# A change to a kernel

A Trainium2 kernel in raw Bass. Each change is traced through the code before it is run; then its result is given, and at the end why.

## The inputs

From the reference program:

~~~python
kernel_name = 'mk_cond_resid_d4_seqx_r8_055f47'
~~~

The reference program's inputs, by name, type and shape:

~~~text
x: float32 [8, 128, 512]
itok_B_2_6: int32 [8]
itok_B_1_7: int32 [8]
itok_B_0_23: int32 [8]
itok_Bx16_0_63: int32 [8, 16]
itok_B_207_1644: int32 [8]
L0_cond_W_gate: float32 [1376, 512]
L0_cond_W_up: float32 [1376, 512]
L0_cond_W_down: float32 [512, 1376]
L0_cond_A_gate: float32 [1, 16, 16, 512]
L0_cond_B_gate: float32 [1, 16, 1376, 16]
L0_cond_A_up: float32 [1, 16, 16, 512]
L0_cond_B_up: float32 [1, 16, 1376, 16]
L0_cond_A_down: float32 [1, 16, 16, 1376]
L0_cond_B_down: float32 [1, 16, 512, 16]
L1_cond_weight: float32 [512, 512]
L1_cond_bias: float32 [512]
L1_cond_lora_a_weights: float32 [8, 16, 512]
L1_cond_lora_b_weights: float32 [8, 512, 16]
L1_cond_scaling_factors: float32 [8]
L2_cond_W: float32 [512, 512]
L2_cond_b: float32 [512]
L2_cond_lora_As: float32 [32, 512, 16]
L2_cond_lora_Bs: float32 [32, 16, 512]
L3_cond_Wq: float32 [4096, 512]
L3_cond_Wk: float32 [1024, 512]
L3_cond_Wv: float32 [1024, 512]
L3_cond_Wo: float32 [512, 4096]
L3_cond_q_norm_w: float32 [128]
L3_cond_k_norm_w: float32 [128]
L3_cond_k_cache: float32 [64, 32, 8, 128]
L3_cond_v_cache: float32 [64, 32, 8, 128]
~~~

## The kernel

This version passes the check below. Parts that the changes do not touch are left out, as marked.

~~~python
from contextlib import ExitStack
import numpy as np
import concourse.bass as bass
from concourse import mybir
F32 = mybir.dt.float32
F32R = mybir.dt.float32r
I32 = mybir.dt.int32
ALU = mybir.AluOpType
ACT = mybir.ActivationFunctionType
AX = mybir.AxisListType
P = 128
B, S, H = 8, 128, 512
KT = H // P
R = 16
F = 1376
FT = -(-F // P)
FROWS = [min(P, F - P * j) for j in range(FT)]
FSUB = 16
FPART = F // FSUB
OSUB = 4
BLK = 4
NT = B * S
TB = BLK * S
D, HQ, HK = 128, 32, 8
REP = HQ // HK
PAGES, PSIZE, NPP = 64, 32, 16
L = NPP * PSIZE
LT = L // P
NK = L + S
JT = NK // P
G = 2
NPAIR = HK // G
HP = G * REP
# ... lines 34 to 37 left out
NEG = -1e30
TWO_PI = 2.0 * np.pi
FIRST = 1
ROUND = 1.5 * 2.0 ** 23
class Count:
    def __init__(self, sem, base=0):
        self.sem, self.base, self.n = sem, base, 0
    def inc(self, ins):
        self.n += 1
        return ins.then_inc(self.sem, 1)
    def value(self, back=0):
        return self.base + (self.n - back)
def build_program(nc, a):
    x, out = a["x"], a["out"]
    x_scratch = nc.dram_tensor("x3_transposed", [B, P, 2 * KT * S], F32).ap()
    rope_scratch = nc.dram_tensor("rope_tables", [B, P, 4 * D], F32).ap()
    ctx = ExitStack()
    with ctx:
        def sem(name):
            return ctx.enter_context(nc.semaphore(name))
        def tensor(scope, name, shape, dt=F32):
            return scope.enter_context(nc.sbuf_tensor(name, shape, dt))
        bank = [ctx.enter_context(nc.psum_tensor(f"bank{i}", [P, 512], F32)) for i in range(2)]
        wide = [ctx.enter_context(nc.psum_tensor(f"wide{i}", [P, 1024], F32)) for i in range(2)]
        tail = [ctx.enter_context(nc.psum_tensor(f"tail{i}", [P, 512], F32)) for i in range(2)]
        ident = tensor(ctx, "ident", [P, P])
        lane = tensor(ctx, "lane", [P, 1], I32)
        lane_f = tensor(ctx, "lane_f", [P, 1])
# ... lines 66 to 73 left out
        seqlens = tensor(ctx, "seqlens", [P, B], I32)
# ... lines 75 to 83 left out
        row_i = tensor(ctx, "row_i", [P, B, KT], I32)
        row_kv = tensor(ctx, "row_kv", [P, B * LT], I32)
# ... lines 86 to 92 stand in the diff
        s_scale = sem("scale_gathered")
        s_dve = sem("dve_step")
# ... lines 95 to 101 stand in the diff
        auT = tensor(w012, "auT", [P, KT, P])
        adT = tensor(w012, "adT", [P, FT, P])
        bgT = tensor(w012, "bgT", [P, F])
        buT = tensor(w012, "buT", [P, F])
        bdT = tensor(w012, "bdT", [P, H])
        a1T = tensor(w012, "a1T", [P, KT, P])
# ... lines 108 to 113 stand in the diff
        wT = tensor(w012, "wT", [P, 2, 2, 2, KT, P], F32R)
        b_ring = tensor(w012, "b_ring", [P, 2, 2, P])
        silu = tensor(w012, "silu", [P, 2, TB])
        wd_raw = tensor(w012, "wd_raw", [P, 2, KT, P])
        down_ring = tensor(w012, "down_ring", [P, 2, 2, 2, TB], F32R)
        wdT, act_hl = down_ring[:, 0], down_ring[:, 1]
        ad_ring = tensor(w012, "ad_ring", [P, 2, P])
        w012.close()
        def flat(t, names):
            return t.rearrange(f"p {names} -> p ({names})")
# ... lines 124 to 139 stand in the diff
        s_w12 = [sem(f"w{i}_loaded") for i in (1, 2)]
        s_ag, s_au, s_ad, s_a1 = (sem(f"{n}_rows_gathered") for n in ("ag", "au", "ad", "a1"))
# ... lines 142 to 157 left out
        s_d = sem("down_tile_used")
# ... lines 159 to 164 left out
        m_free = [sem(f"bank_free{i}") for i in range(2)]
        NLOOP = (FT - 5) // 2
        class Uses:
            def __init__(self):
                self.n, self.loop = [0, 0, 0], [0, 0, 0]
            def value(self, i):
                return self.loop[i] + self.n[i]
# ... lines 172 to 174 left out
        def in_steps(eng, uses, step, prepare, use, between=None):
# ... lines 176 to 192 left out
        def rows(j):
# ... lines 194 to 196 left out
        def half(c):
            return slice(c * TB, (c + 1) * TB)
        def quarter(i):
# ... lines 200 to 203 left out
        early_jobs = [((s_ag, 16), [ag_raw[:, k * P:(k + 1) * P] for k in range(KT)], P, P, agT[:, :, :]),
                      ((s_au, 16), [au_raw[:, k * P:(k + 1) * P] for k in range(KT)], P, P, auT[:, :, :])]
        gate_up_jobs = [j for i, t in enumerate((bgT, buT)) for j in spread((s_perm, i + 1), bgu_perm[i], FPART, FSUB, t[:, :])]
        late_jobs = [((s_ad, 16), [ad_raw[:, i * P:(i + 1) * P] for i in range(j, j + 2)], P, P, adT[:, j:j + 2, :])
# ... lines 208 to 212 left out
        def copy_jobs(eng, copy, which, uses, jobs):
            for i, (_, pieces, n, cols, dst) in enumerate(jobs):
                v = uses.take(i % 2)
                if i % 2 == which:
                    eng.wait_ge(m_full[which], v)
                    src = bank[which][0:n, 0:len(pieces) * P].rearrange("p (t c) -> p t c", c=P)
                    copy(dst, src[:, :, 0:cols]).then_inc(m_free[which], 1)
# ... lines 220 to 223 left out
        def down_tile(j):
            w = a["L0_cond_W_down"]
            return (w[:, j * P:j * P + rows(j)] if isinstance(j, int) else w[:, bass.ds(j * P, P)]).rearrange("(t p) f -> p t f", p=P)
        def load_gate_up(eng, j, buf):
# ... lines 228 to 233 stand in the diff
            @block.sync
# ... lines 235 to 252 stand in the diff
                nc.gpsimd.memset(hot16[:, :], 1.0).then_inc(s_const, 1)
                nc.gpsimd.memset(hot32[:, :], 1.0).then_inc(s_const, 1)
                nc.gpsimd.iota(lane[:, :], [[0, 1]], base=0, channel_multiplier=1).then_inc(s_const, 1)
                pool.wait_ge(s_const, 4)
                nc.gpsimd.affine_select(ident[:, :], ident[:, :], [[-1, P]], ALU.not_equal, 1.0, base=0,
                                        channel_multiplier=1).then_inc(s_const, 1)
                nc.gpsimd.affine_select(hot16[:, :], hot16[:, :], [[-R, B]], ALU.is_ge, 0.0, base=0,
                                        channel_multiplier=1).then_inc(s_const, 1)
                nc.gpsimd.affine_select(hot32[:, :], hot32[:, :], [[-PSIZE, P // PSIZE]], ALU.is_ge, 0.0, base=0,
                                        channel_multiplier=1).then_inc(s_const, 1)
                pool.wait_ge(s_const, 7)
                nc.gpsimd.affine_select(hot16[:, :], hot16[:, :], [[R, B]], ALU.is_ge, 0.0, base=R - 1,
                                        channel_multiplier=-1).then_inc(s_const, 1)
                nc.gpsimd.affine_select(hot32[:, :], hot32[:, :], [[PSIZE, P // PSIZE]], ALU.is_ge, 0.0, base=PSIZE - 1,
                                        channel_multiplier=-1).then_inc(s_const, 1)
# ... lines 268 to 290 left out
                gather(b2T[:, :], row_r[:, 2:3], a["L2_cond_lora_Bs"].rearrange("a r o -> (a r) o"), s_l2)
# ... lines 292 to 297 stand in the diff
                def begin(i):
                    v = uses.value(i)
                    if not (isinstance(v, int) and v == 0):
                        pe.wait_ge(m_free[i], v)
                def fill(i, pieces, n, cols):
                    begin(i)
                    for c, piece in enumerate(pieces):
                        m = piece.shape[0]
                        last = nc.tensor.transpose(bank[i][0:n, c * P:c * P + cols], piece, ident[0:m, 0:m])
                    uses.take(i)
                    last.then_inc(m_full[i], 1)
# ... lines 309 to 318 left out
                def both_parts(out, w, rhs, start):
                    for w_part, r_part in ((0, 0), (0, 1), (1, 0)):
                        last = nc.tensor.matmul(out, w(w_part), rhs(r_part), start=(start and w_part + r_part == 0), stop=False)
                    return last
                pe.wait_ge(s_const, 5)
# ... lines 324 to 330 stand in the diff
                for c in range(2):
                    for i, w in enumerate((agT, auT)):
# ... lines 333 to 361 left out
                for c in range(2):
# ... lines 363 to 366 left out
                    def down_use(j, buf):
# ... lines 368 to 371 left out
                        ins = nc.tensor.matmul(tail[c][:, :], ad_ring[0:n, buf, :], tile(act, j)[0:n, half(c)], start=first, stop=end)
# ... lines 373 to 416 left out
            def _(act_e):
# ... lines 418 to 465 left out
                for c in range(2):
                    def down_prepare(j, buf):
# ... lines 468 to 471 left out
                        ac.copy(act_hl[0:n, buf, 0, :], tile(act, j)[0:n, half(c)]).then_inc(s_ah, 1)
# ... lines 473 to 478 left out
                    if c == 0:
                        w12_jobs(w1T)
                        act_e.dma_start(w12_raw, a["L2_cond_W"].rearrange("(t p) h -> p t h", p=P)).then_inc(s_w12[1], 16)
# ... lines 482 to 487 stand in the diff
                for i in range(B):
# ... lines 489 to 495 stand in the diff
                uses = Uses()
                def then(ins):
                    step.inc(ins)
                    dve.wait_ge(s_dve, step.value())
# ... lines 500 to 569 left out
                def update(n, c, bias):
                    dve.wait_ge(s_grp, 2 * KT * n + KT * c + KT)
                    for h in range(KT):
                        if bias is None:
                            ins = v.tensor_tensor(xT[:, h, half(c)], quarter(h), xT[:, h, half(c)], ALU.add)
                        else:
                            ins = v.scalar_tensor_tensor(xT[:, h, half(c)], quarter(h), bias[:, h:h + 1], xT[:, h, half(c)], ALU.add, ALU.add)
# ... lines 577 to 581 left out
                for c in range(2):
                    def down_prepare(j, buf):
                        n = rows(j)
                        dve.wait_ge(s_ah, j + (c * FT + 1))
                        v.tensor_tensor(act_hl[0:n, buf, 1, :], tile(act, j)[0:n, half(c)], act_hl[0:n, buf, 0, :], ALU.subtract).then_inc(s_al, 1)
# ... lines 587 to 593 left out
                mask_rows(tu, 0, 0, mask1)
# ... lines 595 to 600 stand in the diff
                low_x(1, 0)
# ... lines 602 to 607 stand in the diff
                update(2, 1, bias2)
                low_x(2, 1)
                for i in range(B):
# ... lines 611 to 626 stand in the diff
    vt = tensor(ctx, "vt", [P, 2, JT, G * D], F32R)
    rows_now = tensor(ctx, "rows_now", [P, LT], I32)
    qk = tensor(ctx, "qk", [P, NH, D])
    ra = tensor(ctx, "ra", [P, NH, D])
# ... lines 631 to 648 stand in the diff
    rs = tensor(ctx, "rs", [P, NH])
    nt = tensor(ctx, "nt", [P, NH])
    mx = tensor(ctx, "mx", [P, HP])
    nm = tensor(ctx, "nm", [P, HP])
# ... lines 653 to 661 stand in the diff
    s_rowsnow = sem("rows_now_ready")
# ... lines 663 to 679 stand in the diff
    s_rope = sem("rotated")
# ... lines 681 to 686 left out
    s_pv = sem("values_summed")
# ... lines 688 to 694 stand in the diff
    j_free = sem("new_probs_copied")
    c_full = [sem(f"chunk_full{i}") for i in range(2)]
    c_free = [sem(f"chunk_free{i}") for i in range(2)]
    NWJ = HP + 2 * G
    WC = NWJ // 2
    WO = HP // 2
    FRONT, BACK = (4, 4), (1, 0)
    TURN = [FRONT[i] + BACK[i] for i in range(2)]
    PRE = [WC + WO + FRONT[i] for i in range(2)]
    PAIRC = [WC + WO + B * TURN[i] for i in range(2)]
    def weight_jobs():
        for t in range(HP):
            yield [w_raw[:, t, k * P:(k + 1) * P] for k in range(KT)], wqT[:, :, :, t * P:(t + 1) * P]
# ... lines 708 to 714 stand in the diff
        return pair * B + b
    def turns(eng, turn):
        turn(0, 0, [WC, WC], True, False, "out")
# ... lines 718 to 722 left out
        pair = NPAIR - 1
# ... lines 724 to 729 left out
    def chunks(extra, h):
        if extra == "next":
# ... lines 732 to 759 stand in the diff
            def loads(pair, b, n):
                u = unit(pair, b)
                pool.wait_ge(s_rowskv, pair + FIRST)
                pool.wait_ge(s_sfull, u * HP + 1)
                pool.wait_ge(s_vs, u + FIRST)
                carry(n)
                nc.gpsimd.tensor_copy(rows_now[:, :], row_kv[:, bass.ds(b * LT, LT)]).then_inc(s_rowsnow, 1)
                pool.wait_ge(s_rowsnow, u + 1)
                carry(n + 1)
                nc.gpsimd.dma_start(xTb[:, :, :, :].rearrange("p i k c -> p (i k c)"),
                                    x_scratch[bass.ds(b, 1)].rearrange("o p n -> (o p) n")).then_inc(s_xt, 16)
                pool.wait_ge(s_ropest, 16)
                nc.gpsimd.dma_start(rope[:, :, :].rearrange("p i d -> p (i d)"),
                                    rope_scratch[bass.ds(b, 1)].rearrange("o p n -> (o p) n")).then_inc(s_xt, 16)
                for t in range(LT):
                    nc.gpsimd.indirect_dma_start(k_raw[:, t, :], None, k_rows,
                                                 bass.IndirectOffsetOnAxis(ap=rows_now[:, t:t + 1], axis=0)).then_inc(s_k, 16)
# ... lines 777 to 822 stand in the diff
                n, u = unit(pair, b), unit(pair, b - 1)
                full = [Count(c, before[i]) for i, c in enumerate(c_full)]
                def begin(i):
                    pe.wait_ge(c_free[i], full[i].value() + FIRST)
# ... lines 827 to 903 left out
                if front:
                    transposes(0, [k_raw[:, t, D:2 * D] for t in range(LT)])
                def output(h0, m):
# ... lines 907 to 914 stand in the diff
                if front:
                    pe.wait_ge(s_rope, n * G + 1 + FIRST)
                    transposes(1, [ra[:, i, :] for i in range(REP)])
                    transposes(0, [ra[:, REP + i, :] for i in range(G)])
                if back:
                    output(REP, REP).then_inc(s_y, 1)
                if front:
                    begin(0)
                    begin(1)
                    pe.wait_ge(s_rope, n * G + 2 + FIRST)
# ... lines 925 to 935 left out
            pe.wait_ge(s_w, 48)
            for i, (pieces, _) in enumerate(weight_jobs()):
                pe.wait_ge(c_free[i % 2], full[i % 2].value() + FIRST)
                for c, piece in enumerate(pieces):
                    last = nc.tensor.transpose(bank[i % 2][:, c * P:(c + 1) * P], piece, ident[:, :])
                full[i % 2].inc(last)
            turns(pe, turn)
# ... lines 943 to 955 stand in the diff
                def arrive():
                    full0.n += 1
                    act.wait_ge(c_full[0], full0.value())
                def squares(i, h0, m):
# ... lines 960 to 962 left out
                    last.then_inc(c_free[i], 1)
                def high_probs(g, w):
                    act.wait_ge(t_full[w], u * G + g + 1)
# ... lines 966 to 972 stand in the diff
                                  accum_out=den[:, h:h + 1]).then_inc(s_exp, 1)
                def normalise(of, h):
                    act.wait_ge(s_rden, of * HP + h + 1)
                    ac.activation(pr[:, h, :], pr[:, h, :], ACT.Copy, scale=rden[:, h:h + 1]).then_inc(s_p, 1)
                if front:
                    arrive()
                    act.wait_ge(s_vs, n + FIRST)
                    ac.copy(v_raw[:, LT, :], bank[0][:, G * D:2 * G * D]).then_inc(s_vnew, 1)
                    act.wait_ge(s_rope, n * G + FIRST)
# ... lines 982 to 1002 left out
                if back:
# ... lines 1004 to 1006 left out
                    ac.copy(prT[:, 0, JT - 1, :], bank[0][:, :]).then_inc(s_phi, 1)
                    copy_values(0)
                    copy_values(1)
# ... lines 1010 to 1079 stand in the diff
                def arrive():
                    full1.n += 1
                    dve.wait_ge(c_full[1], full1.value())
                def root():
                    dve.wait_ge(c_free[0], before[0] + 2 + FIRST)
# ... lines 1085 to 1106 left out
                def low_new(g):
                    dve.wait_ge(s_phi, u * 6 + 3 * g + 3)
                    src, done = (bank[0], c_free[0]) if g else (tail[1], j_free)
                    v.tensor_tensor(prT[:, 1, JT - 1, :], src[:, :], prT[:, 0, JT - 1, :], ALU.subtract).then_inc(done, 1)
                def mask_max(h):
                    dve.wait_ge(s_sfull, n * HP + h + 1 + HP)
# ... lines 1113 to 1115 left out
                    dve.wait_ge(s_sfree, n * HP + h + 1 + FIRST)
                    v.tensor_scalar(nm[:, h:h + 1], mx[:, h:h + 1], q_scale[:, 1, head(h)], None, ALU.mult).then_inc(s_nm, 1)
# ... lines 1118 to 1125 stand in the diff
                    low_probs(0, 0)
                    low_probs(0, 1)
                    low_new(0)
                if front:
# ... lines 1130 to 1132 left out
                    then(rotate(0, REP + G, ((0, REP, 0), (REP, G, 1))))
                if back:
# ... lines 1135 to 1146 stand in the diff
                        arrive()
                        v.tensor_copy(qT[:, g, :], bank[1][:, :]).then_inc(c_free[1], 1)
                if extra == "next":
# ... lines 1150 to 1175 stand in the diff
          "L0_cond_B_up", "L0_cond_A_down", "L0_cond_B_down", "L1_cond_weight", "L1_cond_bias", "L1_cond_lora_a_weights",
          "L1_cond_lora_b_weights", "L1_cond_scaling_factors", "L2_cond_W", "L2_cond_b", "L2_cond_lora_As",
          "L2_cond_lora_Bs", "L3_cond_Wq", "L3_cond_Wk", "L3_cond_Wv", "L3_cond_Wo", "L3_cond_q_norm_w",
# ... lines 1179 to 1190 left out
~~~

## The check

Each version is built for the chip and then run in the instruction-level simulator with its race detector on. The run must end, and the outputs must be finite and agree with the reference within bounds. A version can fail by a data race, a semaphore race, a deadlock, NaN or inf, wrong values, a read of memory that it has not written, or a refusal by the build. The simulator fills memory that was never written with NaN and refuses most reads of bytes that still belong to an earlier tile.

## Change 1, to the kernel above

~~~diff
--- before.py
+++ after.py
@@ -86,7 +86,8 @@
         kv_f = tensor(ctx, "kv_f", [P, B * LT])
         scale1 = tensor(ctx, "scale1", [P, 1])
         prime = tensor(ctx, "prime", [P, 16])
-        x_acc = tensor(ctx, "x_acc", [P, B, H])
+        seq_f = tensor(ctx, "seq_f", [P, B])
+        arena = tensor(ctx, "arena", [P, FT * NT])
         s_const = sem("constants_made")
         s_small = sem("small_loaded")
         s_rows = sem("rows_ready")
@@ -95,7 +96,7 @@
         w012 = ExitStack()
         xT = tensor(w012, "xT", [P, KT, NT])
         xh = tensor(w012, "xh", [P, 2, KT, NT], F32R)
-        act = tensor(w012, "act", [P, FT, NT])
+        act = arena[:, :].rearrange("p (j n) -> p j n", j=FT)
         tg = tensor(w012, "tg", [P, NT])
         tu = tensor(w012, "tu", [P, NT])
         agT = tensor(w012, "agT", [P, KT, P])
@@ -108,6 +109,10 @@
         a2T = tensor(w012, "a2T", [P, KT, B, R])
         b1T = tensor(w012, "b1T", [P, H])
         b2T = tensor(w012, "b2T", [P, H])
+        x_tok = tensor(w012, "x_tokens", [P, B, H])
+        normw = tensor(w012, "normw", [P, 2, D])
+        freq = tensor(w012, "freq", [P, D // 2])
+        pos = tensor(w012, "pos", [P, B])
         bias1 = tensor(w012, "bias1", [P, KT])
         bias2 = tensor(w012, "bias2", [P, KT])
         w_raw = tensor(w012, "w_raw012", [P, 2, 2, H])
@@ -124,16 +129,31 @@
         w12_raw = flat(w_raw[:, :, :, :], "s w h").rearrange("p (t h) -> p t h", t=KT)
         w1T = flat(wT[:, :, :, :, :, :], "s w i k c").rearrange("p (i k o) -> p i k o", i=2, k=KT)
         w2T = flat(down_ring[:, :, :, :, :], "t s i n").rearrange("p (i k o) -> p i k o", i=2, k=KT)
-        early = act[:, :, :].rearrange("p j n -> p (j n)")
+        early = arena[:, :]
         NB = FSUB * B * R
         ag_raw, au_raw = early[:, 0:H], early[:, H:2 * H]
         bgu_raw = [early[:, 2 * H + i * NB:2 * H + (i + 1) * NB].rearrange("p (b c) -> p b c", b=B) for i in range(2)]
         bgu_perm = [early[:, 2 * H + (2 + i) * NB:2 * H + (3 + i) * NB].rearrange("p (j c) -> p j c", j=FSUB) for i in range(2)]
-        late = x_acc[:, :, :].rearrange("p b h -> p (b h)")
+        late = x_tok[:, :, :].rearrange("p b h -> p (b h)")
         NO = OSUB * B * R
         ad_raw, a1_raw = late[:, 0:F], late[:, F:F + H]
         bo_raw = [late[:, F + H + i * NO:F + H + (i + 1) * NO].rearrange("p (b c) -> p b c", b=B) for i in range(2)]
         bo_perm = [late[:, F + H + (2 + i) * NO:F + H + (3 + i) * NO].rearrange("p (j c) -> p j c", j=OSUB) for i in range(2)]
+        w_raw3 = arena[:, 0:HP * H].rearrange("p (t h) -> p t h", t=HP)
+        wkv_raw = arena[:, HP * H:(HP + 2 * G) * H].rearrange("p (t h) -> p t h", t=2 * G)
+        pr_flat = arena[:, (HP + 2 * G) * H:(HP + 2 * G) * H + HP * NK]
+        pr = pr_flat.rearrange("p (h k) -> p h k", h=HP)
+        rope_all = pr_flat[:, 0:B * 4 * D].rearrange("p (b i j d) -> p b i j d", b=B, i=2, j=2)
+        trig_in = silu[:, :, :].rearrange("p g (b d) -> p g b d", b=B)
+        trig_out = flat(wd_raw[:, :, :, :], "s t c").rearrange("p (g b d) -> p g b d", g=2, b=B)
+        s_in = sem("norm_weights_loaded")
+        s_w = sem("pair_weights_loaded")
+        s_trig = sem("angles_ready")
+        s_sincos = sem("sines_ready")
+        s_ropemade = sem("rope_tables_made")
+        s_ropest = sem("rope_tables_stored")
+        s_back = sem("x_tokens_ready")
+        s_init = sem("out_started")
         s_x = [sem(f"x_half{i}_loaded") for i in range(2)]
         s_wr = [sem(f"gate_up_tile_loaded{i}") for i in range(2)]
         s_wdr = [sem(f"down_tile_loaded{i}") for i in range(2)]
@@ -228,6 +248,9 @@
             n = rows(j)
             for w, name in enumerate(("L0_cond_W_gate", "L0_cond_W_up")):
                 eng.dma_start(w_raw[0:n, buf, w, :], gate_tile(name, j)).then_inc(s_wr[buf], 16)
+        def back_uses(i):
+            jobs = early_jobs, gate_up_jobs, late_jobs
+            return (2 * KT // 2 + sum(len(j[i::2]) for j in jobs) + FT + 2 * len(range(i, FT, 2)) + 2 * (KT // 2) + B // 2)
         def load_down(eng, j, buf):
             eng.dma_start(wd_raw[:, buf, :, 0:rows(j)], down_tile(j)).then_inc(s_wdr[buf], 16)
         with nc.Block() as block:
@@ -235,18 +258,28 @@
             def _(sp):
                 sp.wait_ge(s_small, 16 * 5)
                 for c in range(2):
-                    sp.dma_start(x_acc[:, c * BLK:(c + 1) * BLK, :], x[c * BLK:(c + 1) * BLK].rearrange("b p h -> p b h")).then_inc(s_x[c], 16)
+                    sp.dma_start(x_tok[:, c * BLK:(c + 1) * BLK, :], x[c * BLK:(c + 1) * BLK].rearrange("b p h -> p b h")).then_inc(s_x[c], 16)
                 for j in range(2):
                     load_gate_up(sp, j, j)
                 for j in range(2):
                     load_down(sp, j, j)
+                sp.dma_start(normw[:, 0, :], a["L3_cond_q_norm_w"].rearrange("(o d) -> o d", o=1).to_broadcast([P, D])).then_inc(s_in, 16)
+                sp.dma_start(normw[:, 1, :], a["L3_cond_k_norm_w"].rearrange("(o d) -> o d", o=1).to_broadcast([P, D])).then_inc(s_in, 16)
+                sp.dma_start(freq[:, :], a["inv_freq"].rearrange("(o d) -> o d", o=1).to_broadcast([P, D // 2])).then_inc(s_in, 16)
+                sp.wait_ge(s_ropemade, 1)
+                sp.dma_start(rope_scratch.rearrange("b p n -> p b n"), rope_all.rearrange("p b i j d -> p b (i j d)")).then_inc(s_ropest, 16)
                 for c in range(2):
                     sp.wait_ge(s_xl, 2 * 2 * KT + (c + 1) * KT)
                     for i in range(c * BLK, (c + 1) * BLK):
                         for part in range(2):
                             sp.dma_start(x_scratch[i].rearrange("p (i k c) -> p i k c", i=2, k=KT)[:, part],
                                          xh[:, part, :, i * S:(i + 1) * S].bitcast(F32)).then_inc(s_xs, 16)
+                for i in range(2):
+                    sp.wait_ge(m_free[i], back_uses(i))
+                sp.dma_start(out.rearrange("b p h -> p b h"), x_tok[:, :, :]).then_inc(s_init, 16)
                 sp.wait_ge(s_xs, 2 * 16 * B)
+                sp.wait_ge(s_ropest, 16)
+                sp.wait_ge(s_init, 16)
             @block.gpsimd
             def _(pool):
                 nc.gpsimd.memset(ident[:, :], 0.0).then_inc(s_const, 1)
@@ -292,6 +325,8 @@
                 for b in range(B):
                     for k in range(KT):
                         gather(a2T[:, k, b, :], row_i[:, b, k:k + 1], a["L2_cond_lora_As"].rearrange("a i r -> (a i) r"), s_l2)
+                pool.wait_ge(s_d, 2 * FT)
+                load_projections(nc, a, 0, w_raw3, wkv_raw, s_w)
             @block.tensor
             def _(pe):
                 uses = Uses()
@@ -324,7 +359,7 @@
                 for c in range(2):
                     pe.wait_ge(s_x[c], 16)
                     for k in range(KT):
-                        fill(k % 2, [x_acc[:, c * BLK + i, k * P:(k + 1) * P] for i in range(BLK)], P, P)
+                        fill(k % 2, [x_tok[:, c * BLK + i, k * P:(k + 1) * P] for i in range(BLK)], P, P)
                 jobs_of(early_jobs)
                 begin(0)
                 begin(1)
@@ -482,6 +517,10 @@
                         updated(0, c)
                 w12_jobs(w2T)
                 updated(0, 1)
+                act_e.wait_ge(s_trig, 1)
+                for i in range(2):
+                    last = ac.activation(trig_out[:, i, :, :], trig_in[:, i, :, :], ACT.Sin)
+                last.then_inc(s_sincos, 1)
                 for n in (1, 2):
                     for c in range(2):
                         updated(n, c)
@@ -489,7 +528,7 @@
                     v = uses.take(i % 2)
                     if i % 2 == 0:
                         act_e.wait_ge(m_full[0], v)
-                        ac.copy(x_acc[:, i, :], bank[0][:, :]).then_inc(m_free[0], 1)
+                        ac.copy(x_tok[:, i, :], bank[0][:, :]).then_inc(m_free[0], 1)
             @block.vector
             def _(dve):
                 step = Count(s_dve)
@@ -595,6 +634,26 @@
                 update(0, 1, None)
                 w12_jobs(w2T)
                 low_x(0, 1)
+                dve.wait_ge(s_in, 48)
+                v.tensor_copy(seq_f[:, :], seqlens[:, :])
+                then(v.tensor_scalar(pos[:, :], seqlens[:, :], lane_f[:, 0:1], None, ALU.add))
+                angle, turned = trig_out[:, 0, :, :], trig_out[:, 1, :, :]
+                for b in range(B):
+                    last = v.tensor_scalar(angle[:, b, :], freq[:, :], pos[:, b:b + 1], None, ALU.mult)
+                then(last)
+                c1 = np.float32(6.28125)
+                c2 = np.float32(np.floor((TWO_PI - float(c1)) * 2.0 ** 21) / 2.0 ** 21)
+                c3 = np.float32(TWO_PI - float(c1) - float(c2))
+                for i, shift in ((0, 0.0), (1, 0.25)):
+                    red = trig_in[:, i, :, :]
+                    then(v.tensor_scalar(turned, angle, 1.0 / TWO_PI, shift, ALU.mult, ALU.add))
+                    then(v.tensor_scalar(turned, turned, ROUND, ROUND, ALU.add, ALU.subtract))
+                    then(v.scalar_tensor_tensor(red, turned, -float(c1), angle, ALU.mult, ALU.add))
+                    then(v.scalar_tensor_tensor(red, turned, -float(c2), red, ALU.mult, ALU.add))
+                    then(v.scalar_tensor_tensor(red, turned, -float(c3), red, ALU.mult, ALU.add))
+                    then(v.tensor_scalar(red, red, shift * TWO_PI, 3.1415925, ALU.add, ALU.min))
+                    then(v.tensor_scalar(red, red, -3.1415925, None, ALU.max))
+                v.tensor_scalar(turned[:, 0, 0:1], pos[:, 0:1], 0.0, None, ALU.mult).then_inc(s_trig, 1)
                 dve.wait_ge(s_bias, 32)
                 update(1, 0, bias1)
                 mask_rows(tu, 1, 1, mask1)
@@ -602,6 +661,17 @@
                 update(1, 1, bias1)
                 mask_rows(tg, 0, 0, mask2)
                 low_x(1, 1)
+                dve.wait_ge(s_sincos, 1)
+                hd = D // 2
+                sin, cos = trig_out[:, 0, :, :], trig_out[:, 1, :, :]
+                for i in range(2):
+                    w1 = normw[:, i:i + 1, 0:hd].to_broadcast([P, B, hd])
+                    w2 = normw[:, i:i + 1, hd:D].to_broadcast([P, B, hd])
+                    v.tensor_tensor(rope_all[:, :, i, 0, 0:hd], cos, w1, ALU.mult)
+                    v.tensor_tensor(rope_all[:, :, i, 0, hd:D], cos, w2, ALU.mult)
+                    v.scalar_tensor_tensor(rope_all[:, :, i, 1, 0:hd], sin, -1.0, w2, ALU.mult, ALU.mult)
+                    last = v.tensor_tensor(rope_all[:, :, i, 1, hd:D], sin, w1, ALU.mult)
+                last.then_inc(s_ropemade, 1)
                 update(2, 0, bias2)
                 mask_rows(tg, 1, 1, mask2)
                 low_x(2, 0)
@@ -611,16 +681,21 @@
                     n = uses.take(i % 2)
                     if i % 2 == 1:
                         dve.wait_ge(m_full[1], n)
-                        v.tensor_copy(x_acc[:, i, :], bank[1][:, :]).then_inc(m_free[1], 1)
-        build_attention(nc, a, ctx, tensor, sem, bank, wide, tail, ident, lane_f, seqlens, row_kv, prime, x_acc, x_scratch, rope_scratch, out)
-def build_attention(nc, a, ctx, tensor, sem, bank, wide, tail, ident, lane_f, seqlens, row_kv, prime, x_acc, x_scratch, rope_scratch, out):
+                        v.tensor_copy(x_tok[:, i, :], bank[1][:, :]).then_inc(m_free[1], 1)
+        build_attention(nc, a, ctx, tensor, sem, bank, wide, tail, ident, seq_f, row_kv, prime, w_raw3, wkv_raw, pr, s_w, s_ropest, x_scratch, rope_scratch, out)
+def load_projections(nc, a, pair, w_raw, wkv_raw, loaded):
+    rows = HP * D
+    nc.gpsimd.dma_start(w_raw, a["L3_cond_Wq"][bass.ds(pair * rows, rows)].rearrange("(t p) h -> p t h", p=P)).then_inc(loaded, 16)
+    for i, w in enumerate(("L3_cond_Wk", "L3_cond_Wv")):
+        nc.gpsimd.dma_start(wkv_raw[:, i * G:(i + 1) * G, :],
+                            a[w][bass.ds(pair * (G * D), G * D)].rearrange("(t p) h -> p t h", p=P)).then_inc(loaded, 16)
+def build_attention(nc, a, ctx, tensor, sem, bank, wide, tail, ident, seq_f, row_kv, prime, w_raw3, wkv_raw, pr, s_w, s_ropest, x_scratch, rope_scratch, out):
     QW = HP * D
-    w_raw = tensor(ctx, "w_raw", [P, HP, H])
+    w_raw = w_raw3
     wo_raw = w_raw[:, :, :].rearrange("p t h -> p (t h)").rearrange("p (t e) -> p t e", t=KT)
-    wkv_raw = tensor(ctx, "wkv_raw", [P, 2 * G, H])
     wqT = tensor(ctx, "wqT", [P, 2, KT, QW], F32R)
     wkvT = tensor(ctx, "wkvT", [P, 2, KT, 2 * G * D], F32R)
-    woT = tensor(ctx, "woT", [P, HP, H])
+    woT = tensor(ctx, "woT", [P, 2, HP, H], F32R)
     xTb = tensor(ctx, "xTb", [P, 2, KT, S], F32R)
     k_raw = tensor(ctx, "k_raw", [P, LT, G * D])
     v_raw = tensor(ctx, "v_raw", [P, JT, G * D])
@@ -631,18 +706,10 @@
     rb = tensor(ctx, "rb", [P, REP + G, D])
     qT = tensor(ctx, "qT", [P, G, REP * S])
     kT = tensor(ctx, "kT", [P, G, NK])
-    pr = tensor(ctx, "pr", [P, HP, NK])
     prT = tensor(ctx, "prT", [P, 2, JT, REP * S], F32R)
-    oT = tensor(ctx, "oT", [P, G, REP * S])
+    oT = tensor(ctx, "oT", [P, 2, G, REP * S], F32R)
+    y = tensor(ctx, "y", [P, H])
     rope = tensor(ctx, "rope", [P, 4, D])
-    rope_all = pr[:, :, :].rearrange("p h k -> p (h k)")[:, 0:B * 4 * D].rearrange("p (b i j d) -> p b i j d", b=B, i=2, j=2)
-    trig_in = qT[:, :, :].rearrange("p g (b d) -> p g b d", b=B)
-    trig_out = oT[:, :, :].rearrange("p g (b d) -> p g b d", b=B)
-    normw = tensor(ctx, "normw", [P, 2, D])
-    freq = tensor(ctx, "freq", [P, D // 2])
-    pos = tensor(ctx, "pos", [P, B])
-    seq_f = tensor(ctx, "seq_f", [P, B])
-    key_no = tensor(ctx, "key_no", [P, NK])
     bias = tensor(ctx, "bias", [P, NK])
     ss = tensor(ctx, "ss", [P, NH])
     var = tensor(ctx, "var", [P, NH])
@@ -653,9 +720,7 @@
     den = tensor(ctx, "den", [P, HP])
     rden = tensor(ctx, "rden", [P, HP])
     q_scale = tensor(ctx, "q_scale", [P, 2, NH])
-    tick = tensor(ctx, "tick", [P, 3])
-    s_in = sem("norm_weights_loaded")
-    s_w = sem("pair_weights_loaded")
+    tick = tensor(ctx, "tick", [P, 4])
     s_xt = sem("xTb_loaded")
     s_k = sem("cached_keys_loaded")
     s_v = sem("cached_values_loaded")
@@ -663,17 +728,14 @@
     s_rowskv = sem("pair_rows_ready")
     s_carry = sem("pool_waits_carried")
     s_keyno = sem("key_numbers_made")
-    s_trig = sem("angles_ready")
-    s_sincos = sem("sines_ready")
     s_step = sem("dve_step3")
     s_wo = sem("out_weights_loaded")
+    s_wohi = sem("out_weights_high_part_ready")
     s_whi = sem("weights_high_part_ready")
     s_vnew = sem("new_values_copied")
     s_vhi = sem("values_high_part_ready")
     s_vs = sem("values_split")
     s_phi = sem("probs_high_part_ready")
-    s_ropemade = sem("rope_tables_made")
-    s_ropest = sem("rope_tables_stored")
     s_kc = sem("new_keys_copied")
     s_q0 = sem("first_queries_copied")
     s_q1 = sem("second_queries_copied")
@@ -688,7 +750,9 @@
     s_o = sem("values_copied")
     s_y = sem("out_share_full")
     s_yadd = sem("out_share_added")
-    s_out = sem("out_stored")
+    s_out = sem("out_share_stored")
+    s_added = sem("last_shares_added")
+    s_ohi = sem("values_high_part_copied")
     t_full = [sem(f"probs_transposed{i}") for i in range(2)]
     t_free = [sem(f"probs_copied{i}") for i in range(2)]
     j_full = sem("new_probs_transposed")
@@ -708,7 +772,7 @@
         for t in range(2 * G):
             yield [wkv_raw[:, t, k * P:(k + 1) * P] for k in range(KT)], wkvT[:, :, :, t * P:(t + 1) * P]
     def out_job(h):
-        return [wo_raw[:, t, h * D:(h + 1) * D] for t in range(KT)], woT[:, h, :]
+        return [wo_raw[:, t, h * D:(h + 1) * D] for t in range(KT)], woT[:, :, h, :].rearrange("p i (t c) -> p i t c", t=KT)
     k_rows = a["L3_cond_k_cache"].rearrange("a s (e g) d -> (a s e) (g d)", g=G)
     v_rows = a["L3_cond_v_cache"].rearrange("a s (e g) d -> (a s e) (g d)", g=G)
     def unit(pair, b):
@@ -732,28 +796,16 @@
             return [(i, job) for i, job in enumerate(weight_jobs()) if i * HP // NWJ == h]
         return [(h, out_job(h))] if extra == "out" else []
     with nc.Block() as block:
-        @block.sync
-        def _(sp):
-            sp.dma_start(normw[:, 0, :], a["L3_cond_q_norm_w"].rearrange("(o d) -> o d", o=1).to_broadcast([P, D])).then_inc(s_in, 16)
-            sp.dma_start(normw[:, 1, :], a["L3_cond_k_norm_w"].rearrange("(o d) -> o d", o=1).to_broadcast([P, D])).then_inc(s_in, 16)
-            sp.dma_start(freq[:, :], a["inv_freq"].rearrange("(o d) -> o d", o=1).to_broadcast([P, D // 2])).then_inc(s_in, 16)
-            sp.wait_ge(s_ropemade, 1)
-            sp.dma_start(rope_scratch.rearrange("b p n -> p b n"), rope_all.rearrange("p b i j d -> p b (i j d)")).then_inc(s_ropest, 16)
-            sp.wait_ge(s_yadd, NPAIR * B + FIRST)
-            sp.dma_start(out.rearrange("b p h -> p b h"), x_acc[:, :, :]).then_inc(s_out, 16)
-            sp.wait_ge(s_out, 16)
         @block.gpsimd
         def _(pool):
             for i, primed in enumerate((s_rowskv, s_vs, s_pv, s_carry, c_free[0], c_free[1], t_free[0], t_free[1],
                                         s_sfree, s_o, s_yadd, s_rope, s_p)):
                 nc.gpsimd.memset(prime[:, i:i + 1], 0.0).then_inc(primed, FIRST)
             nc.gpsimd.memset(prime[:, 15:16], 0.0).then_inc(s_sfull, HP)
-            nc.gpsimd.iota(key_no[:, 0:L], [[1, L]], base=0, channel_multiplier=0,
-                           allow_small_or_imprecise_dtypes=True).then_inc(s_keyno, 1)
-            nc.gpsimd.memset(key_no[:, L:NK], -1.0).then_inc(s_keyno, 1)
+            nc.gpsimd.memset(bias[:, L:NK], 0.0).then_inc(s_keyno, 1)
             nc.gpsimd.memset(tick[:, 1:3], 0.0).then_inc(s_keyno, 1)
-            pool.wait_ge(s_keyno, 3)
-            NCARRY = 1 + 3 * B
+            pool.wait_ge(s_keyno, 2)
+            NCARRY = 1 + 4 * B
             def carry(n):
                 pool.wait_ge(s_carry, n + FIRST)
                 nc.gpsimd.tensor_tensor(tick[:, 2:3], tick[:, 1:2], tick[:, 1:2], ALU.add).then_inc(s_carry, 1)
@@ -777,46 +829,60 @@
                 for t in range(LT):
                     nc.gpsimd.indirect_dma_start(v_raw[:, t, :], None, v_rows,
                                                  bass.IndirectOffsetOnAxis(ap=rows_now[:, t:t + 1], axis=0)).then_inc(s_v, 16)
-            def split_values(pair, b, n):
+            def add_share(u, b, n):
+                pool.wait_ge(s_yadd, u + 1 + FIRST)
+                carry(n)
+                nc.gpsimd.dma_start(out[bass.ds(b, 1)].rearrange("o p h -> (o p) h"), y[:, :], accum_op=ALU.add).then_inc(s_out, 16)
+            def split_values(pair, b, n, shared=True):
                 u = unit(pair, b)
                 pool.wait_ge(s_pv, u * G + FIRST)
+                if shared:
+                    pool.wait_ge(s_out, u * 16 - 16)
                 pool.wait_ge(s_vnew, u + 1)
                 pool.wait_ge(s_v, u * (16 * LT) + 16 * LT)
                 carry(n)
                 nc.gpsimd.tensor_copy(vt[:, 0, :, :], v_raw[:, :, :]).then_inc(s_vhi, 1)
+                nc.gpsimd.iota(bias[:, 0:L], [[1, L]], base=0, channel_multiplier=0,
+                               allow_small_or_imprecise_dtypes=True).then_inc(s_keyno, 1)
                 pool.wait_ge(s_vhi, u + 1)
                 nc.gpsimd.tensor_tensor(vt[:, 1, :, :], v_raw[:, :, :], vt[:, 0, :, :], ALU.subtract).then_inc(s_vs, 1)
-            def load_projections(pair):
-                nc.gpsimd.dma_start(w_raw[:, :, :], a["L3_cond_Wq"][bass.ds(pair * QW, QW)].rearrange("(t p) h -> p t h", p=P)).then_inc(s_w, 16)
-                nc.gpsimd.dma_start(wkv_raw[:, 0:G, :], a["L3_cond_Wk"][bass.ds(pair * (G * D), G * D)].rearrange("(t p) h -> p t h", p=P)).then_inc(s_w, 16)
-                nc.gpsimd.dma_start(wkv_raw[:, G:2 * G, :], a["L3_cond_Wv"][bass.ds(pair * (G * D), G * D)].rearrange("(t p) h -> p t h", p=P)).then_inc(s_w, 16)
             def load_output(pair, n):
                 pool.wait_ge(s_whi, pair * NWJ + HP)
                 carry(n)
                 nc.gpsimd.dma_start(wo_raw, a["L3_cond_Wo"][:, bass.ds(pair * QW, QW)].rearrange("(t p) e -> p t e", p=P)).then_inc(s_wo, 16)
-            load_projections(0)
+            def turn(pair, b, n, share, then_load=None):
+                loads(pair, b, n)
+                if then_load:
+                    then_load()
+                if share is not None:
+                    add_share(unit(pair, b) - 2, share, n + 2)
+                    split_values(pair, b, n + 3)
+                else:
+                    split_values(pair, b, n + 2, False)
             loads(0, 0, 0)
             load_output(0, 2)
-            split_values(0, 0, 3)
+            split_values(0, 0, 3, False)
+            turn(0, 1, 4, None)
+            START = 7
             with pool.Fori(0, NPAIR - 1) as pair:
-                n = pair * NCARRY + 4
-                loads(pair, 1, n)
-                split_values(pair, 1, n + 2)
-                loads(pair, 2, n + 3)
-                load_projections(pair + 1)
-                split_values(pair, 2, n + 5)
+                n = pair * NCARRY + START
+                turn(pair, 2, n, 0, lambda: load_projections(nc, a, pair + 1, w_raw, wkv_raw, s_w))
                 with pool.Fori(0, B - 3) as b:
-                    m = pair * NCARRY + b * 3 + (4 + 6)
-                    loads(pair, b + 3, m)
-                    split_values(pair, b + 3, m + 2)
-                loads(pair + 1, 0, n + 3 * (B - 1))
-                load_output(pair + 1, n + (3 * (B - 1) + 2))
-                split_values(pair + 1, 0, n + 3 * B)
+                    turn(pair, b + 3, pair * NCARRY + b * 4 + (START + 4), b + 1)
+                m = pair * NCARRY + (START + 4 * (B - 2))
+                loads(pair + 1, 0, m)
+                load_output(pair + 1, m + 2)
+                add_share(unit(pair + 1, 0) - 2, B - 2, m + 3)
+                split_values(pair + 1, 0, m + 4)
+                turn(pair + 1, 1, m + 5, B - 1)
             pair = NPAIR - 1
-            with pool.Fori(0, B - 1) as b:
-                m = b * 3 + (pair * NCARRY + 4)
-                loads(pair, b + 1, m)
-                split_values(pair, b + 1, m + 2)
+            with pool.Fori(0, B - 2) as b:
+                turn(pair, b + 2, b * 4 + (pair * NCARRY + START), b)
+            n = pair * NCARRY + (START + 4 * (B - 2))
+            for i in (2, 1):
+                add_share(NPAIR * B - i, B - i, n + 2 - i)
+                pool.wait_ge(s_out, 16 * (NPAIR * B - i + 1))
+                nc.gpsimd.memset(tick[:, 3:4], 0.0).then_inc(s_added, 1)
         @block.tensor
         def _(pe):
             def turn(pair, b, before, front, back, extra):
@@ -907,8 +973,9 @@
                     for h in range(h0, h0 + m):
                         if h % REP == 0:
                             pe.wait_ge(s_o, u * G + h // REP + 1 + FIRST)
-                        last = nc.tensor.matmul(tail[0][:, :], oT[:, h // REP, (h % REP) * S:(h % REP + 1) * S], woT[:, h, :],
-                                                start=(h == 0), stop=(h == HP - 1))
+                        for o_part, w_part in ((0, 0), (0, 1), (1, 0)):
+                            last = nc.tensor.matmul(tail[0][:, :], oT[:, o_part, h // REP, (h % REP) * S:(h % REP + 1) * S], woT[:, w_part, h, :],
+                                                    start=(h == 0 and o_part + w_part == 0), stop=(h == HP - 1 and o_part == 1))
                     return last
                 if back:
                     output(0, REP)
@@ -943,13 +1010,9 @@
         @block.scalar
         def _(act):
             ac = nc.scalar
-            act.wait_ge(s_trig, 1)
-            for i in range(2):
-                last = ac.activation(trig_out[:, i, :, :], trig_in[:, i, :, :], ACT.Sin)
-            last.then_inc(s_sincos, 1)
-            def high_weights(count, i, dst):
-                act.wait_ge(c_full[i % 2], count)
-                ac.copy(dst[:, 0], bank[i % 2][:, :].rearrange("p (t c) -> p t c", t=KT)).then_inc(s_whi, 1)
+            def high_weights(count, src, i, dst, done):
+                act.wait_ge(c_full[i], count)
+                ac.copy(dst[:, 0], src[:, :].rearrange("p (t c) -> p t c", t=KT)).then_inc(done, 1)
             def turn(pair, b, before, front, back, extra):
                 n, u = unit(pair, b), unit(pair, b - 1)
                 full0 = Count(c_full[0], before[0])
@@ -966,7 +1029,7 @@
                     ac.copy(prT[:, 0, 2 * w:2 * w + 2, :], wide[w][:, :].rearrange("p (j c) -> p j c", j=2)).then_inc(s_phi, 1)
                 def copy_values(g):
                     act.wait_ge(s_pv, u * G + g + 1 + FIRST)
-                    ac.copy(oT[:, g, :], tail[g][:, :]).then_inc(s_o, 1)
+                    ac.copy(oT[:, 0, g, :], tail[g][:, :]).then_inc(s_ohi, 1)
                 def exponential(h):
                     act.wait_ge(s_nm, n * HP + h + 1)
                     ac.activation(pr[:, h, :], pr[:, h, :], ACT.Exp, bias=nm[:, h:h + 1], scale=q_scale[:, 0, head(h)],
@@ -1010,70 +1073,39 @@
                 if front:
                     arrive()
                     ac.copy(kT[:, 1, 0:L], bank[0][:, :]).then_inc(c_free[0], 1)
+                if back:
+                    if front:
+                        act.wait_ge(s_vs, n + 1 + FIRST)
+                    else:
+                        act.wait_ge(s_added, 1)
+                    act.wait_ge(s_y, u + 1)
+                    ac.copy(y[:, :], tail[0][:, :]).then_inc(s_yadd, 1)
+                if front:
                     arrive()
                     ac.copy(kT[:, :, L:NK], bank[0][:, 0:G * S].rearrange("p (g c) -> p g c", g=G)).then_inc(c_free[0], 1)
                     for h in range(HP):
                         for i, (_, dst) in chunks(extra, h):
-                            if extra == "next":
-                                high_weights(before[i % 2] + (TURN[i % 2] + i // 2 + 1), i, dst)
-                            elif i % 2 == 0:
-                                arrive()
-                                ac.copy(dst, bank[0][:, :]).then_inc(c_free[0], 1)
+                            done = TURN if back else FRONT
+                            high_weights(before[i % 2] + (done[i % 2] + i // 2 + 1), bank[i % 2], i % 2, dst, s_whi if extra == "next" else s_wohi)
                         exponential(h)
                         if 2 <= h < REP + 2:
                             normalise(n, h - 2)
             for i, (_, dst) in enumerate(weight_jobs()):
-                high_weights(i // 2 + 1, i, dst)
+                high_weights(i // 2 + 1, bank[i % 2], i % 2, dst, s_whi)
             turns(act, turn)
         @block.vector
         def _(dve):
             v = nc.vector
-            step = Count(s_step)
-            def then(ins):
-                step.inc(ins)
-                dve.wait_ge(s_step, step.value())
-            dve.wait_ge(s_in, 48)
-            v.tensor_copy(seq_f[:, :], seqlens[:, :])
-            then(v.tensor_scalar(pos[:, :], seqlens[:, :], lane_f[:, 0:1], None, ALU.add))
-            angle, turned = trig_out[:, 0, :, :], trig_out[:, 1, :, :]
-            for b in range(B):
-                last = v.tensor_scalar(angle[:, b, :], freq[:, :], pos[:, b:b + 1], None, ALU.mult)
-            then(last)
-            c1 = np.float32(6.28125)
-            c2 = np.float32(np.floor((TWO_PI - float(c1)) * 2.0 ** 21) / 2.0 ** 21)
-            c3 = np.float32(TWO_PI - float(c1) - float(c2))
-            for i, quarter in ((0, 0.0), (1, 0.25)):
-                red = trig_in[:, i, :, :]
-                then(v.tensor_scalar(turned, angle, 1.0 / TWO_PI, quarter, ALU.mult, ALU.add))
-                then(v.tensor_scalar(turned, turned, ROUND, ROUND, ALU.add, ALU.subtract))
-                then(v.scalar_tensor_tensor(red, turned, -float(c1), angle, ALU.mult, ALU.add))
-                then(v.scalar_tensor_tensor(red, turned, -float(c2), red, ALU.mult, ALU.add))
-                then(v.scalar_tensor_tensor(red, turned, -float(c3), red, ALU.mult, ALU.add))
-                then(v.tensor_scalar(red, red, quarter * TWO_PI, 3.1415925, ALU.add, ALU.min))
-                then(v.tensor_scalar(red, red, -3.1415925, None, ALU.max))
-            v.tensor_scalar(turned[:, 0, 0:1], pos[:, 0:1], 0.0, None, ALU.mult).then_inc(s_trig, 1)
-            dve.wait_ge(s_sincos, 1)
             half = D // 2
-            sin, cos = trig_out[:, 0, :, :], trig_out[:, 1, :, :]
-            for i in range(2):
-                w1 = normw[:, i:i + 1, 0:half].to_broadcast([P, B, half])
-                w2 = normw[:, i:i + 1, half:D].to_broadcast([P, B, half])
-                v.tensor_tensor(rope_all[:, :, i, 0, 0:half], cos, w1, ALU.mult)
-                v.tensor_tensor(rope_all[:, :, i, 0, half:D], cos, w2, ALU.mult)
-                v.scalar_tensor_tensor(rope_all[:, :, i, 1, 0:half], sin, -1.0, w2, ALU.mult, ALU.mult)
-                last = v.tensor_tensor(rope_all[:, :, i, 1, half:D], sin, w1, ALU.mult)
-            last.then_inc(s_ropemade, 1)
-            dve.wait_ge(s_keyno, 2)
-            first_steps = step.n
             NSTEP = 19
-            def low_weights(count, i, dst):
-                dve.wait_ge(s_whi, count)
+            def low_weights(ready, count, i, dst):
+                dve.wait_ge(ready, count)
                 v.tensor_tensor(dst[:, 1], bank[i % 2][:, :].rearrange("p (t c) -> p t c", t=KT), dst[:, 0],
                                 ALU.subtract).then_inc(c_free[i % 2], 1)
             def turn(pair, b, before, front, back, extra):
                 n, u = unit(pair, b), unit(pair, b - 1)
                 full1 = Count(c_full[1], before[1])
-                at = Count(s_step, n * NSTEP + first_steps)
+                at = Count(s_step, n * NSTEP)
                 def then(ins):
                     at.inc(ins)
                     dve.wait_ge(s_step, at.value())
@@ -1118,8 +1150,10 @@
                 def reciprocal(h):
                     dve.wait_ge(s_exp, n * HP + h + 1)
                     v.reciprocal(rden[:, h:h + 1], den[:, h:h + 1]).then_inc(s_rden, 1)
-                if front:
-                    then(v.tensor_scalar(bias[:, :], key_no[:, :], seq_f[:, bass.ds(b, 1)], NEG, ALU.is_ge, ALU.mult))
+                def low_values(g):
+                    dve.wait_ge(s_ohi, u * G + g + 1)
+                    v.tensor_tensor(oT[:, 1, g, :], tail[g][:, :], oT[:, 0, g, :], ALU.subtract).then_inc(s_o, 1)
+                if front:
                     arrive()
                     v.tensor_copy(qk[:, 0:REP, :], bank[1][:, :].rearrange("p (h d) -> p h d", d=D)).then_inc(s_q0, 1)
                 if back:
@@ -1135,12 +1169,16 @@
                     low_probs(1, 0)
                     low_probs(1, 1)
                     low_new(1)
+                    low_values(0)
                 if front:
                     root()
                     keys = ra[:, REP:REP + G, :]
                     v.tensor_tensor(keys, keys, rs[:, REP:REP + G].rearrange("p (h o) -> p h o", o=1).to_broadcast([P, G, D]), ALU.mult).then_inc(s_rope, 1)
                     arrive()
                     v.tensor_copy(kT[:, 0, 0:L], bank[1][:, :]).then_inc(c_free[1], 1)
+                if back:
+                    low_values(1)
+                if front:
                     rotate(REP + G, REP, ((REP + G, REP, 0),)).then_inc(s_rope, 1)
                 if front:
                     for g in range(G):
@@ -1150,26 +1188,23 @@
                     dve.wait_ge(s_v, (pair + 1) * (B * 16 * LT))
                     v.tensor_scalar(row_kv[:, :], row_kv[:, :], 1.0, None, ALU.add).then_inc(s_rowskv, 1)
                 if front:
+                    dve.wait_ge(s_keyno, n + 3)
+                    then(v.tensor_scalar(bias[:, 0:L], bias[:, 0:L], seq_f[:, bass.ds(b, 1)], NEG, ALU.is_ge, ALU.mult))
                     dve.wait_ge(s_p, n * HP + FIRST)
                     for h in range(HP):
                         mask_max(h)
                         for i, (_, dst) in chunks(extra, h):
                             if extra == "next":
-                                low_weights(pair * NWJ + (NWJ + i + 1), i, dst)
-                            elif i % 2 == 1:
-                                arrive()
-                                v.tensor_copy(dst, bank[1][:, :]).then_inc(c_free[1], 1)
+                                low_weights(s_whi, pair * NWJ + (NWJ + i + 1), i, dst)
+                            else:
+                                low_weights(s_wohi, pair * HP + (i + 1), i, dst)
                         if h >= 2:
                             reciprocal(h - 2)
                     reciprocal(HP - 2)
                     reciprocal(HP - 1)
                     assert at.n == NSTEP, at.n
-                if back:
-                    dve.wait_ge(s_y, u + 1)
-                    now = x_acc[:, bass.ds(B - 1 if isinstance(b, int) and b == 0 else b - 1, 1), :]
-                    v.tensor_tensor(now, tail[0][:, :].rearrange("p (o h) -> p o h", o=1), now, ALU.add).then_inc(s_yadd, 1)
             for i, (_, dst) in enumerate(weight_jobs()):
-                low_weights(i + 1, i, dst)
+                low_weights(s_whi, i + 1, i, dst)
             turns(dve, turn)
 _NAMES = ["x", "itok_B_2_6", "itok_B_1_7", "itok_B_0_23", "itok_Bx16_0_63", "itok_B_207_1644",
           "L0_cond_W_gate", "L0_cond_W_up", "L0_cond_W_down", "L0_cond_A_gate", "L0_cond_B_gate", "L0_cond_A_up",
~~~

### Trace

1. Hunks in order.
 - Context tensors: `x_acc` goes; `seq_f` and `arena` [P, 11*1024] arrive. `act` becomes a view of `arena`. `x_tok`, `normw`, `freq`, `pos` go into `w012`.
 - Views: `w_raw3`, `wkv_raw`, `pr`, `rope_all` on `arena`; `trig_in` on `silu`, `trig_out` on `wd_raw`. Eight semaphores are declared earlier.
 - First block: SP loads norms, stores rope tables and writes `out` from `x_tok`. Pool loads pair 0's weights after `s_d`. ACT does the sines, DVE the angles and tables.
 - Attention: `woT` and `oT` get two F32R parts, `y` is new, and `key_no` is replaced by an iota into `bias`.
 - Pool: shares are added to `out` by accumulating DMAs; carry numbers change.
 - ACT/DVE: out weights are split (`s_wohi`), values are split (`s_ohi`), ACT copies `y`, the DVE addition to `x_acc` goes, and the step base becomes 0.

2. Space. Attention tensors in bytes: wqT 32768, wkvT 16384, woT 32768, xTb 4096, k_raw 4096, v_raw 5120, vt 10240, qk and ra 5120 each (taking NH as HP+G=10), rb 3072, qT 4096, kT 5120, prT 20480, oT 8192, y 2048, rope 2048, bias 2560. They sum to 163328. With `arena` 45056 and `ident` 512 the total is 208896. The Trainium skill's SBUF page gives about 208 KiB usable, so about 3,900 remain. Printed small tensors (row_i, row_kv, kv_f, ss and the like) take about 1 KB. Some small context tensors and NH's definition are left out, so the margin is probable, not proved. The `w012` phase sums to 203328 including `arena`, plus the same context, and is lower.

3. Does `arena` hold its views? HP*H=4096, 2*G*H=2048 and HP*NK=5120 elements give 11264 = 11*1024. `rope_all` uses 6144 to 10240. `silu` and `wd_raw` each have 1024 elements = 2*8*64. All fit.

4. Are the overlaid bytes dead when written? Pool waits `s_d` for `2 * FT` = 22 before `load_projections`. The line that increments `s_d` is left out; its name and count match one per tile and half. PE's uses of tile `act` follow ACT's and DVE's preparation. DVE writes `rope_all` after `update(1, 1, bias1)`, long after the down phase. Angles go into `silu` and `wd_raw` after `update(0, 1, None)`, whose `s_grp` wait follows the last down product. `w2T` lies in `down_ring` and `w12_raw` in `w_raw012`, neither touched.

5. Can ACT and DVE block each other over the sines? DVE reaches the angle code after `w12_jobs(w2T)` and `low_x(0, 1)`; ACT waits `s_trig` after `updated(0, 1)`. DVE's `s_in` 48 comes from three SP loads issued before SP's first new wait. SP waits `s_ropemade` after DVE's `low_x(1, 1)`, and the x_scratch stores behind it feed no engine in this block. No cycle. `seq_f` is read only in the second block.

6. Is `out` seeded correctly? SP waits both `m_free` totals from `back_uses`, then stores `x_tok`. The total per bank is 4 for x, the jobs, 11 gate/up uses, 12 or 10 down uses, 4 for w12 and 4 for the final fills. The final fills match `B // 2`, but the middle loops and `late_jobs` are partly left out. A total too high would hang and one too low would race; no printed line contradicts it. `sp.wait_ge(s_init, 16)`, `s_ropest` and `s_xs` finish before `w012` bytes are reused.

7. Carry numbers. Unit 0 uses 0..3, `turn(0, 1, 4, None)` uses 4..6, so START=7. In a pair trip, b=2 uses n..n+3; the inner five use n+4 to n+23; m=n+24 gives loads m, m+1, load_output m+2, share m+3, split m+4; then `turn(pair + 1, 1, m + 5, ...)` ends at m+8. The sum is 33 = `1 + 4 * B`. The last pair runs six turns, 24, and two shares take n and n+1. This agrees.

8. Can two accumulates or a `y` overwrite overlap? The Trainium skill's DMA page warns that an accumulating DMA needs the earlier one's semaphore. `split_values` for unit u waits `u * 16 - 16`, meaning shares 0..u-2 have landed. Share u-1 is issued one turn later, so the DMAs are serial. First trip: unit 2 issues share 0 and waits 16. ACT in turn n copies `y` for n-1 after `s_vs` reaches n+1+FIRST, which follows shares through n-2. In the last turn ACT waits `s_added`, after `s_out` 16*31, so share 30 has landed. Pool then adds share 31 and waits 512.

9. Does the ACT wait on `s_vs` close a cycle? Pool's split of n needs `s_pv` through n-1, `s_vnew` n+1 and the v loads. ACT increments `s_vnew` at the turn's start, and PE sums the values before its output. Share n-2 needs `y` from turn n-1. PE's second `output` needs `low_values(1)`, behind DVE's copy of `kT[:, 0, 0:L]` from transposes issued earlier. `s_rope` n*G+1 is incremented before `low_values(1)`. PE's key transposes into bank 0 need ACT's `kT[:, 1, 0:L]` copy, which precedes ACT's `y` wait. No cycle.

10. PSUM tails. ACT reads `tail[g]` and increments `s_ohi`; DVE waits u*G+g+1, reads the same bank and increments `s_o`; PE waits `s_o` before `output` overwrites tail 0. The engines therefore take turns in a bank. `start` holds only at h=0 with both parts 0 and `stop` only on the last product, so the 24 products form one group. Both operands are F32R.

11. Out weights. At pair 0, `done` is FRONT (4,4); job 0 waits before+5 on bank 0, job 7 waits before+4+3+1=8 on bank 1. Later pairs have `back`, hence TURN (5,4). ACT increments `s_wohi` and DVE waits pair*8+i+1, then frees the bank once, as the former single copy did. ACT's chunk h precedes `exponential(h)` and DVE's follows `mask_max(h)`; the reciprocal for h-2 comes after, and ACT asks for it after its own chunk. No cycle. PE uses both banks again before output, so both weight parts are complete.

12. `bias`. Pool's two setup increments are waited, then one iota follows per unit. DVE waits n+3, i.e. 3 at n=0 and 34 at n=31. Could iota overwrite the previous mask early? The pool wait `s_pv` u*G+FIRST follows every head of the previous unit. The tail stays 0, equal to the former -1 compare times NEG in effect. One `then` moved, so NSTEP stays 19; with the removed steps the base n*19 starts at zero.

13. Forecast: the printed order and counts close. The riskiest new access is ACT's `y` overwrite against the accumulating DMA, closed by `pool.wait_ge(s_out, u * 16 - 16)` through `s_vs`. Remaining risk is the tight space total and the hidden `m_free` and `s_d` counts. A pass is expected.

Verdict before the run: it passes the check (chance of passing: 77 in 100).

### Result

The version passed the check.

## Why change 1 passed

A near version failed with a data race:

~~~text
RaceCondition: Single-core race (core 0)
WRITE(y) without proper synchronization with prior op READ(y) that updates out_share_stored to 16, but this WRITE only waited on out_share_stored >= 0. The prior op is SDMA packets on SWDGE queue 0 (qPoolDynamic) engines 0,1,2,3,4,5,6,7,8,9,10,11,12,13,14,15 (#107 on engine 0).
Prior Instruction I-2892 :  PL DMACopy out=[dt.float32@out_set:[[512, 128], [1, 512]]] in=[dt.float32@y_set:[[512, 128], [1, 512]]] queue=qPoolDynamic mode=Copy oob_is_err=True cce_op=AluOpType.add single_packet=False ant_dge_precooked=False  update:S[out_share_stored]+=16
[cut]
~~~

From that version to this one:

~~~diff
--- before.py
+++ after.py
@@ -834,7 +834,9 @@
                 carry(n)
                 nc.gpsimd.dma_start(out[bass.ds(b, 1)].rearrange("o p h -> (o p) h"), y[:, :], accum_op=ALU.add).then_inc(s_out, 16)
-            def split_values(pair, b, n):
+            def split_values(pair, b, n, shared=True):
                 u = unit(pair, b)
                 pool.wait_ge(s_pv, u * G + FIRST)
+                if shared:
+                    pool.wait_ge(s_out, u * 16 - 16)
                 pool.wait_ge(s_vnew, u + 1)
                 pool.wait_ge(s_v, u * (16 * LT) + 16 * LT)
@@ -857,8 +859,8 @@
                     split_values(pair, b, n + 3)
                 else:
-                    split_values(pair, b, n + 2)
+                    split_values(pair, b, n + 2, False)
             loads(0, 0, 0)
             load_output(0, 2)
-            split_values(0, 0, 3)
+            split_values(0, 0, 3, False)
             turn(0, 1, 4, None)
             START = 7
~~~

The riskiest point is the single buffer `y`. ACT rewrites it once per unit with `ac.copy(y[:, :], tail[0][:, :])` while Pool's accumulating DMA for the previous unit may still be reading it.

In turn n ACT first waits `act.wait_ge(s_vs, n + 1 + FIRST)`, that is, for the split of unit n. That split now begins behind `pool.wait_ge(s_out, u * 16 - 16)`. For unit 2 the value is 16: share 0 has landed before ACT writes the share of unit 1. For a general n, shares 0 to n-2 have landed. The last turn goes through `s_added`, raised after `s_out` reaches 496.

The near version lacks only that wait and its `shared` switch. Its Pool issued the DMA before the split, but issue does not prove that `y` was read. The message shows this: the prior `READ(y)` is the `DMACopy` with `cce_op=AluOpType.add`, it raises `out_share_stored` to 16, and the write "only waited on out_share_stored >= 0". The writer's id is not printed; it is likely ACT's copy in turn 2.

The rule comes from the message, and the Trainium skill's DMA page agrees: only the full completion count shows that a transfer has finished. `False` for units 0 and 1 drops waits for -16 and 0, of which the one for 0 would have held nothing.

The trace in hindsight. The forecast was right. Step 8 decided it: it found the chain from `s_out` through `s_vs` to the `y` copy, with 16 at unit 2, 496 before the last copy and 512 at the end, all of which recount correctly. No step that bears on the result is proved false, but step 1 miscounts: of the eight semaphores six are moved up, while `s_back` and `s_init` are new. The sums 163328, 208896 and 203328, the 33 carries and the waits 3 and 34 also hold. Step 2 took NH as 10, steps 4 and 6 rested on left-out `s_d` and `m_free` lines, and step 9 on left-out transposes. The pass settles in the check the doubts about space, the `back_uses` totals and cycles; on a chip this is not run.

To carry over. When a reused SBUF buffer becomes the source of a DMA, trace its next overwrite back to something that proves that DMA complete, such as a wait on its own completion semaphore, at the first reuse and the last. A compute instruction's signal that merely follows the DMA's issue on the same engine, as `s_vs` did here, is not enough.
